# A change to a kernel

A Trainium2 kernel in raw Bass. Each change is traced through the code before it is run; then its result is given, and at the end why.

## The inputs

The reference program's inputs, by name, type and shape:

~~~text
x: float32 [4, 512, 256]
ctx_1024: float32 [4, 64, 256]
L0_attn_q_weight: float32 [256, 16, 16]
L0_attn_v_weight: float32 [256, 16, 16]
L0_attn_out_w: float32 [256, 256]
L0_attn_out_b: float32 [256]
L0_xattn_Wq: float32 [256, 1024]
L0_xattn_bq: float32 [1024]
L0_xattn_Wk: float32 [256, 1024]
L0_xattn_bk: float32 [1024]
L0_xattn_Wv: float32 [256, 1024]
L0_xattn_bv: float32 [1024]
L0_xattn_Wo: float32 [1024, 256]
L0_xattn_bo: float32 [256]
L0_ffn_Ws: float32 [256, 8]
L0_ffn_bs: float32 [8]
L0_ffn_W1: float32 [8, 256, 1024]
L0_ffn_b1: float32 [8, 1024]
L0_ffn_W2: float32 [8, 1024, 256]
L0_ffn_b2: float32 [8, 256]
~~~

## The kernel

This version passes the check below. Parts that the changes do not touch are left out, as marked.

~~~python
def build_program(nc, A, out):
    import concourse.bass as bass
    from concourse import mybir
    from concourse.alu_op_type import AluOpType as ALU
    from contextlib import ExitStack
    import numpy as np
    F32, F32R, BF16 = mybir.dt.float32, mybir.dt.float32r, mybir.dt.bfloat16
    I32, U32 = mybir.dt.int32, mybir.dt.uint32
    ACT = mybir.ActivationFunctionType
    AX = mybir.AxisListType
    P = 128
    T, B, D = A["x"].shape
    ROWS = T * B
    NT = ROWS // P
    NJ = B // P
    MC = D // P
    HS = A["L0_attn_q_weight"].shape[1]
    HD = D // HS
    CB, CK, _ = A["ctx_1024"].shape
    HX = 16
    DK = A["L0_xattn_Wq"].shape[1] // HX
    HK = HX * CK
    NC = HX * DK // P
    E = A["L0_ffn_Ws"].shape[1]
    CAP = ROWS // E
    F = A["L0_ffn_W1"].shape[2]
    FC = F // P
    NH = CAP // P
    PAIRS = [(0, 1), (0, 2), (0, 3), (2, 3), (1, 3), (1, 2)]
# ... lines 30 to 35 stand in the diff
    out_rows = out.rearrange("t (j p) d -> p (t j) d", p=P)
    out_flat = out.rearrange("t b d -> (t b) d")
    xn3_dram = nc.dram_tensor("xn3_rows", (ROWS, D), F32, kind="Internal").ap()
    xn3_tiles = xn3_dram.rearrange("(i p) d -> p i d", p=P)
    ctx_rows = A["ctx_1024"].rearrange("b k d -> (b k) d").rearrange("(a p) d -> p a d", p=P)
    chunked = lambda w: w.rearrange("(c p) n -> p c n", p=P)
    wq_s = chunked(A["L0_attn_q_weight"].rearrange("m h d -> m (h d)"))
    wv_s = chunked(A["L0_attn_v_weight"].rearrange("m h d -> m (h d)"))
    ow_s = chunked(A["L0_attn_out_w"])
    class At:
        def __init__(self, i, o, size):
            self.i, self.o, self.size = i, o, size
            self.n = i * size + o
        def __add__(self, k):
            return At(self.i, self.o + k, self.size)
        def within(self, count):
            return not isinstance(self.n, int) or 0 <= self.n < count
        @property
        def slot(self):
            return self.o % 2
        @property
# ... lines 57 to 61 left out
    def wait(eng, sem, value):
        if isinstance(value, int) and value <= 0:
            return
        eng.wait_ge(sem, value)
    class Order:
        def __init__(self, eng, sem):
            self.eng, self.sem, self.base, self.k = eng, sem, 0, 0
        def __call__(self, ins):
            self.k += 1
            ins.then_inc(self.sem, 1)
            self.eng.wait_ge(self.sem, self.base + self.k)
        def enter(self, i, links):
            self.before, self.links = self.base + self.k, links
            self.base, self.k = self.before + i * links, 0
        def leave(self, rounds):
            assert self.k == self.links, f"{self.k} links in the loop's body"
            self.base, self.k = self.before + rounds * self.links, 0
    ctx = ExitStack()
    with ctx:
        sem = lambda name: ctx.enter_context(nc.semaphore(name))
        def region(tensors, stack=None):
            got = [(stack or ctx).enter_context(nc.sbuf_tensor(n, s, d)) for n, s, d in tensors]
            return got if len(got) > 1 else got[0]
        def overlay(*sets):
            def size(tensors):
                return sum(int(np.prod(s[1:])) * (2 if d == BF16 else 4) for _, s, d in tensors)
            order = sorted(range(len(sets)), key=lambda k: size(sets[k]))
            got = {}
            for k in order[:-1]:
                with ExitStack() as turn:
                    got[k] = [turn.enter_context(nc.sbuf_tensor(n, s, d)) for n, s, d in sets[k]]
            got[order[-1]] = [ctx.enter_context(nc.sbuf_tensor(n, s, d)) for n, s, d in sets[order[-1]]]
            return [got[k] for k in range(len(sets))]
        ident, mask16 = region([("ident", [P, P], F32), ("mask16", [P, P], F32)])
        blk_ones, blk_tri = region([("blk_ones", [P, P], BF16), ("blk_tri", [P, P], BF16)])
        one_col = region([("one_col", [P, 2], F32)])
        neg_half = region([("neg_half", [P, NT], F32)])
        eps_col, warm = region([("eps_col", [P, 1], F32), ("warm", [P, 1], F32)])
        bias_cols, b1_cols = region([("bias_cols", [P, 3 * NC], F32), ("b1_cols", [P, E * FC], F32)])
        bo_bc, ws_sb, bs_bc = region([("bo_bc", [P, D], F32), ("ws_sb", [P, MC, E], F32), ("bs_bc", [P, E], F32)])
        stats, mv, rstd = region([("stats", [P, NT, 6], F32), ("mv", [P, NT, 2], F32), ("rstd", [P, NT], F32)])
        nmean = region([("nmean", [P, NT], F32)])
# ... lines 104 to 110 stand in the diff
        nmean3, neg_one = region([("nmean3", [P, 2], F32), ("neg_one", [P, 1], F32)])
        kT = region([("kT", [P, 2, CB * CK], F32)])
        (X,), (onehot, iota_rep, xg) = overlay(
            [("X", [P, NT, D], F32)],
            [("onehot", [P, 2, P, NT], BF16), ("iota_rep", [P, P, NT], BF16), ("xg", [P, 2, NH, D], F32)])
        (V_T,), (h_hi, h_lo) = overlay(
            [("V_T", [P, NC, CB, CK], F32)],
            [("h_hi", [P, FC, CAP], F32R), ("h_lo", [P, FC, CAP], F32R)])
        (G_hi, G_lo), (W1_hi, W1_lo), (_, W1_raw) = overlay(
            [("G_hi", [P, MC, CB, HK], F32R), ("G_lo", [P, MC, CB, HK], F32R)],
            [("W1_hi", [P, MC, 4, F], F32R), ("W1_lo", [P, MC, 4, F], F32R)],
            [("beside1", [P, MC, 4, F], F32), ("W1_raw", [P, MC, 4, F], F32)])
        (H_hi, H_lo), attn, (W2_hi, W2_lo), (_, W2_raw) = overlay(
            [("H_hi", [P, CB, NC, D], F32R), ("H_lo", [P, CB, NC, D], F32R)],
            [("xn1", [P, T, D], F32), ("xnT", [P, MC, T, P], F32), ("q", [P, 2, T, D], F32),
             ("dif0", [P, NP, D], F32), ("sq", [P, NP, D], F32), ("acc", [P, T, D], F32),
             ("wqa", [P, MC, D], F32), ("wva", [P, MC, D], F32),
             ("owa", [P, MC, D], F32), ("owT", [P, MC, D], F32), ("Nw", [P, MC, D], F32),
             ("MTs", [P, MC, P], F32), ("dist", [P, NP, HS], F32),
             ("Wk", [P, MC, HK], F32), ("ctx_sb", [P, 2, D], F32), ("bias_raw", [3 * NC, P], F32),
             ("b1_raw", [E * FC, P], F32),
             ("outb_bc", [P, D], F32), ("Wq", [P, MC, HK], F32)],
            [("W2_hi", [P, 4, FC, D], F32R), ("W2_lo", [P, 4, FC, D], F32R)],
            [("beside2", [P, 4, FC, D], F32), ("W2_raw", [P, 4, FC, D], F32)])
        (xn1, xnT, q, dif0, sq, acc, wqa, wva, owa, owT, Nw, MTs, dist, Wk, ctx_sb,
         bias_raw, b1_raw, outb_bc, Wq) = attn
        dif = [dif0[:], Wq[:].rearrange("p a n -> p (a n)")[:, 0:NP * D].rearrange("p (a n) -> p a n", a=NP)]
        (WqT, mixT, _, ctxT, Wv, Wo), late, ffn = overlay(
            [("WqT", [P, NC, D], F32), ("mixT", [P, MC, T, P], F32), ("room", [P, 2 * D], F32),
             ("ctxT", [P, MC, CB * CK], F32), ("Wv", [P, MC, HK], F32),
             ("Wo", [P, NC, D], F32)],
            [("prob", [P, 2, HX, CK], F32), ("xn2", [P, 2, D], F32), ("xT_hi", [P, 2, MC, P], F32R),
# ... lines 143 to 157 stand in the diff
        q_banks = ctx.enter_context(nc.psum_tensor("q_banks", [P, T, D], F32))
        banks += [q_banks[:, 2 * m:2 * m + 2].rearrange("p a n -> p (a n)") for m in range(2)]
        banks += [bank(i) for i in range(4, 8)]
        ex = banks[7][:, 0:(NP + 1) * HS].rearrange("p (a h) -> p a h", h=HS)
        den = banks[7][:, 128:128 + T * HS].rearrange("p (a h) -> p a h", h=HS)
        rden = banks[7][:, 256:256 + T * HS].rearrange("p (a h) -> p a h", h=HS)
        ld_x = [sem(f"ld_x{j}") for j in range(NJ)]
        ld = {n: sem(f"ld_{n}") for n in ("cols", "ctx", "wqa", "attw", "outb", "small", "wq", "wk", "wv")}
        xn3_stored = sem("xn3_stored")
        x2_stored = sem("x2_stored")
        ident_ready, mask_ready, consts_ready, ones_ready = (
            sem(n) for n in ("ident_ready", "mask_ready", "consts_ready", "ones_ready"))
        pool_order, dve_order = sem("pool_order"), sem("dve_order")
        full = [sem(f"full{b}") for b in range(8)]
        cols_ready, ctxT_ready, owT_ready, MT_ready, Nw_ready = (
            sem(n) for n in ("cols_ready", "ctxT_ready", "owT_ready", "MT_ready", "Nw_ready"))
        WqT_ready, bq_placed, kv_ready = (
            sem(n) for n in ("WqT_ready", "bq_placed", "kv_ready"))
        G_hi_ready, G_ready = (sem(n) for n in ("G_hi_ready", "G_ready"))
        V_ready = sem("V_ready")
        H_hi_ready, H_ready = sem("H_hi_ready"), sem("H_ready")
# ... lines 179 to 230 left out
        def bank_free(what):
# ... lines 232 to 234 left out
            return banks[b]
        def bank_full(eng, what):
            b, n, _ = where[what]
            eng.wait_ge(full[b], n + 1)
            return banks[b]
# ... lines 240 to 247 left out
        def bias_load(eng, k, name):
            eng.dma_start(bias_raw[k * NC:(k + 1) * NC, :], A[name].rearrange("(c p) -> c p", p=P)).then_inc(ld["cols"], 16)
        def row_broadcast(ap, n):
            return ap.rearrange("(a n) -> a n", a=1).to_broadcast([P, n])
# ... lines 252 to 266 left out
        def pool_constants(pool, order):
# ... lines 268 to 272 left out
            g.affine_select(out=ident[:], in_=ident[:], compare_op=ALU.not_equal, fill=1.0, base=0,
                            pattern=[[-1, P]], channel_multiplier=1).then_inc(ident_ready, 1)
        def pool_tables(pool, order):
# ... lines 276 to 278 left out
            order(g.affine_select(out=m16, in_=m16, compare_op=ALU.is_ge, fill=0.0, base=0,
                                  pattern=[[-HD, P // HD], [0, HD]], channel_multiplier=1))
            g.affine_select(out=m16, in_=m16, compare_op=ALU.is_ge, fill=0.0, base=HD - 1,
                            pattern=[[HD, P // HD], [0, HD]], channel_multiplier=-1).then_inc(mask_ready, 1)
        def pool_more_tables(pool, order):
# ... lines 284 to 286 left out
            order(g.affine_select(out=b16, in_=b16, compare_op=ALU.is_ge, fill=0.0, base=0,
                                  pattern=[[-NT, E], [0, NT]], channel_multiplier=1))
            order(g.affine_select(out=b16, in_=b16, compare_op=ALU.is_ge, fill=0.0, base=NT - 1,
                                  pattern=[[NT, E], [0, NT]], channel_multiplier=-1))
            order(g.affine_select(out=blk_tri[:], in_=blk_ones[:], compare_op=ALU.is_gt, fill=0.0, base=0,
                                  pattern=[[1, P]], channel_multiplier=-1))
            g.memset(one_col[:], 1.0)
            g.memset(trials_f[:, :, 0], 0.0)
            for r in range(SEARCHES):
                ins = g.memset(trials_f[:, r, 1:2], float(4 ** (SEARCHES - 1 - r)))
            order(ins)
            g.tensor_scalar(trials_f[:, :, 2], trials_f[:, :, 1], 2.0, None, ALU.mult)
            g.tensor_scalar(trials_f[:, :, 3], trials_f[:, :, 1], 3.0, None, ALU.mult).then_inc(consts_ready, 1)
        def pool_part1(pool, order):
            g = nc.gpsimd
            def inverse_std(tiles, var_ready, n, done):
                pool.wait_ge(var_ready, n)
                order(g.tensor_scalar(rstd[:, tiles], mv[:, tiles, 1], EPS, None, ALU.add))
                k = len(range(*tiles.indices(NT)))
                order(g.tensor_tensor(rstd[:, tiles], rstd[:, tiles], neg_half[:, 0:k], ALU.pow))
                order(g.tensor_tensor(nmean[:, tiles], mv[:, tiles, 0], rstd[:, tiles], ALU.mult))
                g.tensor_scalar(nmean[:, tiles], nmean[:, tiles], -1.0, None, ALU.mult).then_inc(done, 1)
# ... lines 309 to 315 left out
            for s in range(NJ):
                if s >= 1:
                    pool.wait_ge(scaled, s)
                    g.tensor_tensor(acc[:], acc[:], q[:, (s - 1) % 2], ALU.add).then_inc(mixed, 1)
                pool.wait_ge(xn1_ready, T * (s + 1))
                g.tensor_tensor(X[:, s::NJ, :], X[:, s::NJ, :],
                                outb_bc[:].unsqueeze(1).to_broadcast([P, T, D]), ALU.add).then_inc(xb_ready, 1)
# ... lines 323 to 331 left out
        def pair_sums(eng, w, order):
            order(eng.tensor_tensor(acc[:, 0:4:3, :], w[:, 0:3:2, :], w[:, 1:4:2, :], ALU.add))
            order(eng.tensor_tensor(acc[:, 1:3, :], w[:, 5:6, :].to_broadcast([P, 2, D]), w[:, 4:0:-3, :], ALU.add))
            order(eng.tensor_tensor(acc[:, 0:4:3, :], acc[:, 0:4:3, :], w[:, 2:5:2, :], ALU.add))
            return eng.tensor_tensor(acc[:, 1:3, :], acc[:, 1:3, :], w[:, 0:4:3, :], ALU.subtract)
# ... lines 337 to 439 left out
        def dve_part1(dve, order):
            v = nc.vector
            def statistics(j, var_ready):
                for t in range(T):
                    ins = v.bn_stats(stats[:, t * NJ + j, :], X[:, t * NJ + j, :])
                order(ins)
                for t in range(T):
                    ins = v.bn_aggr(mv[:, t * NJ + j, :], stats[:, t * NJ + j, :])
                ins.then_inc(var_ready, 1)
            def low_parts(c):
                for h in range(2):
                    ps = bank_full(dve, f"G{c}{h}")
                    dve.wait_ge(G_hi_ready, 2 * c + h + 1)
                    v.scalar_tensor_tensor(out=of_head(G_lo, c, h), in0=by_chunk(ps), scalar=DK ** -0.5,
                                           in1=raw(of_head(G_hi, c, h)), op0=ALU.mult,
                                           op1=ALU.subtract).then_inc(G_ready, 1)
            def WqT_evac(k):
                ps = v3(bank_full(dve, f"WqT{k}")[:], 2)
                for c in range(2):
                    ins = v.tensor_scalar(WqT[:, 2 * k + c, 0:D - 1], ps[:, c, 0:D - 1], ps[:, c, D - 1:D], None,
                                          ALU.subtract)
                ins.then_inc(WqT_ready, 1)
            def add_residual(j):
                dve.wait_ge(xb_ready, j + 1)
                for m in range(2):
                    ps = bank_full(dve, f"y{j}{m}")
                    rows = X[:, 2 * m * NJ + j:(2 * m + 1) * NJ + j + 1:NJ, :]
                    v.tensor_tensor(rows, v3(ps[:], 2), rows, ALU.add).then_inc(x1_ready, 1)
# ... lines 468 to 470 left out
            def scale(j):
                dve.wait_ge(summed, j + 1)
                v.tensor_tensor(by_head(acc[:]), by_head(acc[:]),
                                rden.rearrange("p a h -> p (a h)").unsqueeze(2).to_broadcast([P, T * HS, HD]),
                                ALU.mult).then_inc(scaled, 1)
            by_head = lambda ap: ap.rearrange("p a (h d) -> p (a h) d", d=HD)
            def differences(s):
# ... lines 478 to 481 left out
                v.tensor_tensor(w[:, 0:3], q_banks[:, 1:4], Q[:, 0:1].to_broadcast([P, 3, D]), ALU.subtract)
                v.tensor_tensor(w[:, 3:5], q_banks[:, 3:4].to_broadcast([P, 2, D]), Q[:, 2:0:-1], ALU.subtract)
                v.tensor_tensor(w[:, 5:6], q_banks[:, 2:3], Q[:, 1:2], ALU.subtract).then_inc(dif_ready, 1)
            def distances(s):
# ... lines 486 to 488 left out
                v.tensor_reduce(dist[:].rearrange("p a h -> p (a h)"),
                                sq[:].rearrange("p a (h d) -> p (a h) d", d=HD), AX.X, ALU.add).then_inc(dist_ready, 1)
            def weigh(s):
                dve.wait_ge(ex_ready, s + 1)
                for t, first, step in ((0, 0, 1), (1, 4, 1), (2, 1, 2), (3, 2, 1)):
                    ins = v.tensor_reduce(den[:, t], ex[:, first:first + 2 * step + 1:step].rearrange("p a h -> p h a"),
                                          AX.X, ALU.add)
                order(ins)
                order(v.tensor_scalar(den, den, 1.0, None, ALU.add))
                order(v.reciprocal(rden, den))
                v.tensor_scalar(rden[:, 2:4], rden[:, 2:4], -1.0, None, ALU.mult)
                w = dif[s % 2]
                v.tensor_tensor(by_head(w), by_head(w),
                                ex[:, 0:NP].rearrange("p a h -> p (a h)").unsqueeze(2).to_broadcast([P, NP * HS, HD]),
                                ALU.mult).then_inc(weighted, 1)
            for j in range(NJ):
                dve.wait_ge(ld_x[j], 16)
                statistics(j, var1_ready)
                if j == 1:
                    dve.wait_ge(mask_ready, 1)
                    ps = bank_full(dve, "MT")
                    v.tensor_tensor(MTs[:], v3(ps[:, 0:MC * P], MC), mask16[:].unsqueeze(1).to_broadcast([P, MC, P]),
                                    ALU.mult).then_inc(MT_ready, 1)
            differences(0)
            dve.wait_ge(cols_ready, 1)
            v.tensor_copy(WqT[:, :, D - 1], bias_cols[:, 0:NC]).then_inc(bq_placed, 1)
            WqT_evac(0)
            distances(0)
            WqT_evac(1)
            weigh(0)
# ... lines 519 to 525 stand in the diff
                    add_residual(s - 2)
                if s < NJ:
                    differences(s)
                    if s == 1:
                        low_parts(low[0])
                        low = low[1:]
                    scale(s - 1)
                    if s >= 2:
                        statistics2(s - 2)
                    distances(s)
                    weigh(s)
                if s < NJ - 1:
                    for c in low:
                        low_parts(c)
                    continue
                low_parts(low[0])
                if s == NJ - 1:
                    dve.wait_ge(weighted, NJ)
                    dve.wait_ge(full[1], where[f"M{NJ - 2}1"][1] + 1)
                    pair_sums(v, dif[s % 2], order).then_inc(summed, 1)
                    scale(s)
                    dve.wait_ge(scaled, NJ)
                    v.tensor_tensor(acc[:], acc[:], q[:, s % 2], ALU.add).then_inc(mixed, 1)
                add_residual(s - 1)
                statistics2(s - 1)
                for c in low[1:]:
# ... lines 552 to 681 left out
        LEAD_T, LEAD, LAG = 3, 2, 1
        steps = lambda a, b: [At(0, k, NJ) for k in range(a, b)]
        DONE = LAG + 1
# ... lines 685 to 687 left out
        def run_steps(step, H_chunk=None, H_before=H_BEFORE):
            for nth, k in enumerate(STEPS):
                for c in H_before[nth] if H_chunk and k in H_STEPS else ():
                    H_chunk(c)
                step(k)
        def sc(slot):
            return [banks[2 * slot], banks[2 * slot + 1]]
# ... lines 695 to 715 left out
        def dve_H(dve):
            def H_chunk(c):
                for m in range(2):
                    ps = bank_full(dve, f"H{c}{m}")
                    dve.wait_ge(H_hi_ready, 2 * c + m + 1)
                    nc.vector.tensor_tensor(H_lo[:, 2 * m:2 * m + 2, c], v3(ps[:], 2), raw(H_hi[:, 2 * m:2 * m + 2, c]),
                                            ALU.subtract).then_inc(H_ready, 1)
# ... lines 723 to 735 left out
        def pe_step(pe, k):
            t = nc.tensor
            nxt, new, cur, done = k + LEAD_T, k + LEAD, k, k + (-DONE)
# ... lines 739 to 741 left out
            if cur.within(NT):
# ... lines 743 to 746 left out
                for g in range(2):
                    if k is H_STEPS[-1] and g == 1:
                        pe.wait_ge(H_ready, 2 * NC - 1)
                    for c in range(4):
                        o = (4 * g + c) * P
                        mm = t.transpose(banks[4 + g][:, c * P:(c + 1) * P], flat[:, o:o + P], ident[:])
                    mm.then_inc(PT_full, 1)
            if nxt.within(NT):
# ... lines 755 to 757 left out
                for m in range(MC):
                    mm = t.transpose(banks[6][:, m * P:(m + 1) * P], xn2[:, s, m * P:(m + 1) * P], ident[:])
            if done.within(NT):
# ... lines 761 to 764 left out
                for m in range(MC):
                    mm = t.transpose(banks[6][:, D + m * P:D + (m + 1) * P], xn3[:, s, m * P:(m + 1) * P], ident[:])
            mm.then_inc(T_full, 1)
            if new.within(NT):
                s, n, b = new.slot, new.n, new.group
# ... lines 770 to 777 left out
            if cur.within(NT):
# ... lines 779 to 782 left out
                for g in range(2):
                    pe.wait_ge(PT_ready, 2 * n + g + 1)
                    for c in range(4 * g, 4 * g + 4):
                        mm = product3(banks[7][:, 0:D], PT_hi[:, s, c], PT_lo[:, s, c], H_hi[:, b, c], H_lo[:, b, c],
                                      c == 0, c == NC - 1)
            if done.within(NT):
# ... lines 789 to 792 left out
                for m in range(MC):
                    mm = t.matmul(banks[7][:, bass.ds(D + n * E, E)], xn3T[:, s, m], ws_sb[:, m],
# ... lines 795 to 799 left out
        def act_step(act, k, H_chunk):
            a = nc.scalar
            ahead, nxt, new, cur, old, done = k + LEAD_T + 1, k + LEAD_T, k + LEAD, k, k + (-LAG), k + (-DONE)
            if cur.within(NT):
                s, n = cur.slot, cur.n
                for g in range(2):
                    act.wait_ge(PT_full, 2 * n + g + 1)
                    a.activation(PT_hi[:, s, 4 * g:4 * g + 4], v3(banks[4 + g][:], 4), ACT.Copy).then_inc(PT_hi_ready, 1)
            if done.within(NT):
                s, n = done.slot, done.n
                act.wait_ge(T_full, n + DONE + LEAD_T + 1)
                a.activation(xn3T[:, s], v3(banks[6][:, D:2 * D], MC), ACT.Copy).then_inc(xn3T_ready, 1)
            if nxt.within(NT):
# ... lines 813 to 815 left out
                a.activation(xT_hi[:, s], v3(banks[6][:, 0:D], MC), ACT.Copy).then_inc(xT_hi_ready, 1)
# ... lines 817 to 821 left out
            for nth in halves_at(k):
                W_high(act, nth)
# ... lines 824 to 829 left out
            if new.within(NT):
                s, n = new.slot, new.n
# ... lines 832 to 835 left out
        def pool_step(pool, k, order):
            g = nc.gpsimd
            nxt, old, normed = k + LEAD_T, k + (-LAG), k + 1
            if old.within(NT):
                s, n = old.slot, old.n
                pool.wait_ge(var3_ready, n + 1)
                order(g.tensor_tensor(rstd3[:, s:s + 1], mv3[:, s, 1:2], eps_col[:], ALU.add))
                g.tensor_tensor(nmean3[:, s:s + 1], mv3[:, s, 0:1], neg_one[:], ALU.mult)
                order(g.tensor_tensor(rstd3[:, s:s + 1], rstd3[:, s:s + 1], neg_half[:, 0:1], ALU.pow))
                g.tensor_tensor(nmean3[:, s:s + 1], nmean3[:, s:s + 1], rstd3[:, s:s + 1],
                                ALU.mult).then_inc(rstd3_ready, 1)
            if normed.within(NT):
                s, n = normed.slot, normed.n
                pool.wait_ge(rsum_ready, n + 1)
                g.tensor_tensor(prob[:, s], prob[:, s], rsum[:, s].unsqueeze(2).to_broadcast([P, HX, CK]),
                                ALU.mult).then_inc(prob_ready, 1)
            if nxt.within(NT):
                n = nxt.n
                pool.wait_ge(xn2_ready, n + 1)
                g.tensor_tensor(X[:, n, :], X[:, n, :], bo_bc[:], ALU.add).then_inc(x1b_ready, 1)
            for nth in halves_at(k):
                W_low(pool, nth)
        PLACES = 4
        W1_loaded, W2_loaded = ([sem(f"{w}_loaded{p}") for p in range(PLACES)] for w in ("W1", "W2"))
        W1_hi_ready, W2_hi_ready, W1_ready, W2_ready, W1_late, W2_late = (
            sem(n) for n in ("W1_hi_ready", "W2_hi_ready", "W1_ready", "W2_ready", "W1_late", "W2_late"))
        def load_W1(sp, e):
            sp.dma_start(W1_raw[:, :, e % PLACES],
                         A["L0_ffn_W1"][e].rearrange("(c p) f -> p c f", p=P)).then_inc(W1_loaded[e % PLACES], 16)
        def load_W2(sp, e):
            sp.dma_start(W2_raw[:, e % PLACES],
                         A["L0_ffn_W2"][e].rearrange("(c p) d -> p c d", p=P)).then_inc(W2_loaded[e % PLACES], 16)
        def half(nth):
            e, j = nth // 4, nth % 4
# ... lines 870 to 878 stand in the diff
            if j < 2:
                act.wait_ge(scores_full, NJ * (e + 1))
                act.wait_ge(W1_loaded[p], 16)
                nc.scalar.activation(W1_hi[:, part, p], W1_raw[:, part, p], ACT.Copy).then_inc(W1_hi_ready, 1)
            else:
                act.wait_ge(out_full, NJ * (e + 1))
                act.wait_ge(W2_loaded[p], 16)
                nc.scalar.activation(W2_hi[:, p, part], W2_raw[:, p, part], ACT.Copy).then_inc(W2_hi_ready, 1)
        def W_low(pool, nth):
            e, j, part = half(nth)
            p = e % PLACES
            W, hi, lo, hi_ready, ready = ((W1_raw, W1_hi, W1_lo, W1_hi_ready, W1_ready) if j < 2 else
                                          (W2_raw, W2_hi, W2_lo, W2_hi_ready, W2_ready))
            at = (slice(None), part, p) if j < 2 else (slice(None), p, part)
            pool.wait_ge(hi_ready, 2 * e + j % 2 + 1)
            nc.gpsimd.tensor_tensor(lo[at], W[at], raw(hi[at]), ALU.subtract).then_inc(ready, 1)
        def dve_step(dve, k, order):
            v = nc.vector
            nxt, new, cur, old, normed = k + LEAD_T, k + LEAD, k, k + (-LAG), k + 1
            if old.within(NT):
                s, n = old.slot, old.n
                dve.wait_ge(out_full, n + 1)
                dve.wait_ge(x1b_ready, n + 1)
                v.tensor_tensor(X[:, n, :], banks[7][:, 0:D], X[:, n, :], ALU.add).then_inc(x2_ready, 1)
                dve.wait_ge(x2_ready, n + 1)
            def PT_low():
                for g in range(2):
                    dve.wait_ge(PT_hi_ready, 2 * cur.n + g + 1)
                    c = slice(4 * g, 4 * g + 4)
                    v.tensor_tensor(PT_lo[:, cur.slot, c], v3(banks[4 + g][:], 4), raw(PT_hi[:, cur.slot, c]),
                                    ALU.subtract).then_inc(PT_ready, 1)
            if not new.within(NT):
# ... lines 911 to 915 left out
                if normed.within(NT):
                    dve.wait_ge(exp_ready, normed.n + 1)
                    order(v.tensor_reduce(sums[:, normed.slot], prob[:, normed.slot], AX.X, ALU.add))
                    v.reciprocal(rsum[:, normed.slot], sums[:, normed.slot]).then_inc(rsum_ready, 1)
            else:
                if normed.within(NT):
                    dve.wait_ge(exp_ready, normed.n + 1)
                    last = v.tensor_reduce(sums[:, normed.slot], prob[:, normed.slot], AX.X, ALU.add)
# ... lines 924 to 933 left out
            if nxt.within(NT):
                s, n = nxt.slot, nxt.n
                dve.wait_ge(xT_hi_ready, n + 1)
                v.tensor_tensor(xT_lo[:, s], v3(banks[6][:, 0:D], MC), raw(xT_hi[:, s]), ALU.subtract).then_inc(xT_ready, 1)
            if new.within(NT):
                s, n = new.slot, new.n
# ... lines 940 to 945 left out
                for g in range(2):
# ... lines 947 to 949 left out
                    ins = v.tensor_tensor(prob[:, s, hs], ps, mx[:, s, hs].unsqueeze(2).to_broadcast([P, 8, CK]),
                                          ALU.subtract)
                ins.then_inc(shifted, 1)
# ... lines 953 to 965 left out
        def pe_part2(pe):
            pe.wait_ge(ones_ready, 1)
            pe.wait_ge(ld["small"], 48)
            run_steps(lambda k: pe_step(pe, k), H_chunk=pe_H(pe))
        def act_part2(act):
            H_of = act_H(act)
            def H_chunk(c):
                for nth, chunks in enumerate(H_BEFORE_ACT):
                    if c == chunks[0]:
                        act.wait_ge(rstd2_ready, nth + 1)
                        wait(act, T_full, nth - 1)
                        if nth < 2:
                            nc.scalar.activation(xn2[:, nth, D - 1:D], one_col[:, nth:nth + 1], ACT.Copy)
                        nc.scalar.activation(xn2[:, nth % 2, 0:D - 1], X[:, nth, 0:D - 1], ACT.Identity,
                                             bias=nmean[:, nth:nth + 1], scale=rstd[:, nth:nth + 1]).then_inc(xn2_ready, 1)
                H_of(c)
            run_steps(lambda k: act_step(act, k, H_chunk), H_chunk=H_chunk, H_before=H_BEFORE_ACT)
        def dve_part2(dve, order):
            run_steps(lambda k: dve_step(dve, k, order), H_chunk=dve_H(dve))
        def pool_part2(pool, order):
            pool.wait_ge(ld["small"], 48)
            run_steps(lambda k: pool_step(pool, k, order))
        shifted3, exp3_ready, probs_ready, keysT_full, count_full, count_ready = (
            sem(n) for n in ("shifted3", "exp3_ready", "probs_ready", "keysT_full", "count_full",
                             "count_ready"))
        ranks_ready, offsets_full, pos_ready, posT_full, vals_split = (
            sem(n) for n in ("ranks_ready", "offsets_full", "pos_ready", "posT_full", "vals_split"))
# ... lines 993 to 1002 stand in the diff
            else:
                eng.wait_ge(W2_late, e - PLACES + 2)
        def dve_part3(dve, order):
            v = nc.vector
            dve.wait_ge(logits_full, DONE)
            order(v.tensor_tensor(logits[:], v3(banks[7][:, D:D + NT * E], NT),
                                  bs_bc[:].unsqueeze(1).to_broadcast([P, NT, E]), ALU.add))
            order(v.tensor_reduce(rowmax[:], logits[:], AX.X, ALU.max))
            v.tensor_tensor(logits[:], logits[:], rowmax[:].unsqueeze(2).to_broadcast([P, NT, E]),
                            ALU.subtract).then_inc(shifted3, 1)
            dve.wait_ge(exp3_ready, 1)
            order(v.tensor_reduce(rowmax[:], logits[:], AX.X, ALU.add))
            order(v.reciprocal(rowmax[:], rowmax[:]))
# ... lines 1016 to 1040 stand in the diff
            v.tensor_tensor_scan(rank_gt[:], ones_f[:], gt[:], 0.0, ALU.mult, ALU.add)
            order(v.tensor_tensor_scan(rank_eq[:], ones_f[:], eq[:], 0.0, ALU.mult, ALU.add))
            v.tensor_copy(cnt[:, 0:1], rank_gt[:, P - 1:P])
            v.tensor_copy(cnt[:, 1:2], rank_eq[:, P - 1:P]).then_inc(ranks_ready, 1)
            dve.wait_ge(offsets_full, 1)
            order(v.tensor_copy(offs[:, 0:3], banks[1][:, 8:11]))
            order(v.tensor_tensor(offs[:, 1:2], offs[:, 1:2], offs[:, 2:3], ALU.add))
            v.scalar_tensor_tensor(out=rank_gt[:], in0=rank_gt[:], scalar=offs[:, 0:1], in1=gt[:], op0=ALU.add, op1=ALU.mult)
            order(v.scalar_tensor_tensor(out=rank_eq[:], in0=rank_eq[:], scalar=offs[:, 1:2], in1=eq[:],
                                         op0=ALU.add, op1=ALU.mult))
            v.tensor_tensor(keys[:], rank_gt[:], rank_eq[:], ALU.add).then_inc(pos_ready, 1)
            dve.wait_ge(posT_full, 1)
            posT = v3(banks[0][:, 0:P], E)
            order(v.tensor_scalar(second[:], posT, P + 0.5, None, ALU.is_ge))
            order(v.scalar_tensor_tensor(out=posm[:], in0=second[:], scalar=-float(P), in1=posT, op0=ALU.mult, op1=ALU.add))
            dve.wait_ge(vals_split, 1)
            split_vals(0, 1, order)
        def split_vals(a, b, order):
            v = nc.vector
            both = second[:, a:b].unsqueeze(3).to_broadcast([P, b - a, NT, NV])
            order(v.tensor_tensor(vals_h[:, a:b, :, 1], vals[:, a:b], both, ALU.mult))
            v.tensor_tensor(vals_h[:, a:b, :, 0], vals[:, a:b], vals_h[:, a:b, :, 1], ALU.subtract)
        def act_part3(act):
            act.wait_ge(shifted3, 1)
# ... lines 1065 to 1071 stand in the diff
            pool.wait_ge(x2_stored, 16 * NT // NJ)
            pool.wait_ge(out_full, NT)
            g.iota(iota_rep[:], pattern=[[1, P], [0, NT]], base=1, channel_multiplier=0,
                   allow_small_or_imprecise_dtypes=True).then_inc(iota_ready, 1)
            g.iota(vals[:, :, :, 0], pattern=[[0, E], [1, NT]], base=0, channel_multiplier=0,
                   allow_small_or_imprecise_dtypes=True)
            order(g.iota(vals[:, :, :, 1], pattern=[[0, E], [0, NT]], base=0, channel_multiplier=1,
                         allow_small_or_imprecise_dtypes=True))
            pool.wait_ge(probs_ready, 1)
            order(g.tensor_copy(vals[:, :, :, 2], probs[:]))
            order(g.tensor_tensor(rest[:], probs[:], vals[:, :, :, 2], ALU.subtract))
            order(g.tensor_copy(vals[:, :, :, 3], rest[:]))
            order(g.tensor_tensor(rest[:], rest[:], vals[:, :, :, 3], ALU.subtract))
            g.tensor_copy(vals[:, :, :, 4], rest[:]).then_inc(vals_split, 1)
        def pe_part3(pe):
            t = nc.tensor
            pe.wait_ge(probs_ready, 1)
            t.transpose(banks[0][:, 0:P], flat3(probs[:]), ident[:]).then_inc(keysT_full, 1)
            for r in range(SEARCHES):
                pe.wait_ge(count_ready, r + 1)
                t.matmul(banks[1][:, 0:3], blk_ones[:], cnt[:], start=True, stop=True).then_inc(count_full, 1)
            pe.wait_ge(ranks_ready, 1)
            t.matmul(banks[1][:, 8:10], blk_tri[:], cnt[:, 0:2], start=True, stop=True)
            t.matmul(banks[1][:, 10:11], blk_ones[:], cnt[:, 0:1], start=True, stop=True).then_inc(offsets_full, 1)
            pe.wait_ge(pos_ready, 1)
            t.transpose(banks[0][:, 0:P], keys[:], ident[:]).then_inc(posT_full, 1)
# ... lines 1098 to 1106 left out
        def sp_part4(sp):
# ... lines 1108 to 1111 left out
            for e in range(PLACES, E):
                sp.wait_ge(up_full, (FC // 2) * (e - PLACES + 1))
                load_W1(sp, e)
                sp.wait_ge(down_full, NH * (e - PLACES + 1))
                load_W2(sp, e)
        def pe_part4(pe):
            t = nc.tensor
            def list_of(x):
                pe.wait_ge(onehot_ready, x.n + 1)
                wait(pe, gates_ready, x.n)
                for i in range(NT):
                    mm = t.matmul(banks[5][:, 0:NH * NV], onehot[:, x.slot, :, i],
                                  vals_h[:, x.n, i].rearrange("p h v -> p (h v)"), start=i == 0, stop=i == NT - 1)
                mm.then_inc(list_full, 1)
            for k in EXPERTS:
# ... lines 1127 to 1129 left out
                if cur.within(E):
                    e, s = cur.n, cur.slot
                    pe.wait_ge(xgT_ready, e + 1)
                    p = e % PLACES
                    wait_W1(pe, e)
                    for f in range(FC):
                        bank = banks[f // 2]
# ... lines 1137 to 1140 left out
                        for m in range(MC):
                            mm = product3(o, W1_hi[:, m, p, fs], W1_lo[:, m, p, fs], xgT_hi[:, s, m], xgT_lo[:, s, m],
# ... lines 1143 to 1145 left out
                if nxt.within(E):
# ... lines 1147 to 1149 left out
                    for m in range(MC):
                        for h in range(NH):
                            mm = t.transpose(banks[4][:, m * CAP + h * P:m * CAP + (h + 1) * P],
                                             xg[:, s, h, m * P:(m + 1) * P], ident[:])
                    mm.then_inc(xgT_full, 1)
                for h in range(NH):
                    if cur.within(E):
# ... lines 1157 to 1160 left out
                        for f in range(FC):
# ... lines 1162 to 1164 left out
                            mm = product3(banks[6 + h][:, 0:D], h_hi[:, f, hs], h_lo[:, f, hs], W2_hi[:, p, f], W2_lo[:, p, f],
# ... lines 1166 to 1169 left out
        def act_part4(act):
            a = nc.scalar
            for k in EXPERTS:
                nxt, cur = k + 1, k
                if cur.within(E):
                    e = cur.n
                    for g in range(FC // 2):
# ... lines 1177 to 1179 left out
                        for f in (2 * g, 2 * g + 1):
                            ins = a.activation(hbuf[:, g % 2, f % 2], banks[g][:, (f % 2) * CAP:(f % 2 + 1) * CAP],
                                               ACT.Gelu_apprx_tanh, bias=b1_cols[:, e * FC + f:e * FC + f + 1])
                        ins.then_inc(gelu_ready, 1)
                if nxt.within(E):
# ... lines 1185 to 1187 left out
                    a.activation(xgT_hi[:, s], v3(banks[4][:], MC), ACT.Copy).then_inc(xgT_hi_ready, 1)
                if cur.within(E) and PLACES <= (k + 3).n < E:
                    e = (k + 3).n
                    p = e % PLACES
# ... lines 1192 to 1197 left out
        def pool_part4(pool, order):
            g = nc.gpsimd
            for k in EXPERTS:
# ... lines 1201 to 1210 left out
                                             bounds_check=ROWS - 1, oob_is_err=False).then_inc(gathered[s], 16)
                if cur.within(E):
                    e = cur.n
                    if e == 0:
                        pool.wait_ge(x2_stored, 16 * NT // NJ)
                    for h in range(NH):
                        pool.wait_ge(yg_ready, NH * e + h + 1)
                        if h == 0:
                            wait(pool, added, 16 * NH * e)
                        g.indirect_dma_start(out_flat, bass.IndirectOffsetOnAxis(ap=idx[:, e, h:h + 1], axis=0),
                                             ybuf[:, h], None, bounds_check=ROWS - 1, oob_is_err=True,
                                             compute_op=ALU.add).then_inc(added, 16)
            pool.wait_ge(added, 16 * NH * E)
        def dve_part4(dve, order):
            v = nc.vector
            dve.wait_ge(iota_ready, 1)
            def outputs(e):
                for h in range(NH):
                    dve.wait_ge(down_full, NH * e + h + 1)
                    dve.wait_ge(b2_loaded, 16)
                    wait(dve, added, 16 * NH * e)
# ... lines 1232 to 1238 stand in the diff
                                             (W2_raw, W2_hi, W2_lo, W2_hi_ready, W2_late))
                dve.wait_ge(hi_ready, 2 * (e + 1))
                at = (slice(None), slice(None), p) if layer == 1 else (slice(None), p)
                v.tensor_tensor(lo[at], W[at], raw(hi[at]), ALU.subtract).then_inc(late, 1)
            def onehot_of(x):
                wait(dve, list_full, x.n - 1)
                v.tensor_tensor(onehot[:, x.slot], posm[:, x.n].unsqueeze(1).to_broadcast([P, P, NT]), iota_rep[:],
                                ALU.is_equal).then_inc(onehot_ready, 1)
            for k in EXPERTS:
                nxt2, nxt, cur = k + 2, k + 1, k
                if not cur.within(E):
                    if nxt2.n == 1:
                        split_vals(1, E, order)
                    onehot_of(nxt2)
                if cur.within(E):
                    e = cur.n
                    for g_ in range(FC // 2):
                        n = (FC // 2) * e + g_
                        dve.wait_ge(gelu_ready, n + 1)
                        if g_ == 0:
                            wait(dve, down_full, NH * e)
                        fs = slice(2 * g_, 2 * g_ + 2)
                        v.tensor_copy(h_hi[:, fs], hbuf[:, g_ % 2]).then_inc(h_hi_ready, 1)
                        dve.wait_ge(h_hi_ready, n + 1)
                        v.tensor_tensor(h_lo[:, fs], hbuf[:, g_ % 2], raw(h_hi[:, fs]), ALU.subtract).then_inc(h_ready, 1)
                if nxt.within(E):
                    e, s = nxt.n, nxt.slot
                    dve.wait_ge(xgT_hi_ready, e + 1)
                    v.tensor_tensor(xgT_lo[:, s], v3(banks[4][:], MC), raw(xgT_hi[:, s]), ALU.subtract).then_inc(xgT_ready, 1)
                if nxt2.within(E) and cur.within(E):
                    onehot_of(nxt2)
                if cur.within(E):
                    for layer, e in LOW_AT[cur.n][:1]:
                        W_low_late(layer, e)
                if nxt2.within(E):
                    e, s = nxt2.n, nxt2.slot
                    dve.wait_ge(list_full, e + 1)
                    order(v.tensor_copy(list_sb[:, s], v3(banks[5][:, 0:NH * NV], NH)))
                    v.scalar_tensor_tensor(out=idx[:, e], in0=list_sb[:, s, :, 0], scalar=float(P), in1=list_sb[:, s, :, 1],
                                           op0=ALU.mult, op1=ALU.add).then_inc(idx_ready, 1)
                    v.tensor_reduce(gates[:, e], list_sb[:, s, :, 2:NV], AX.X, ALU.add).then_inc(gates_ready, 1)
                if cur.within(E):
                    for layer, e in LOW_AT[cur.n][1:]:
# ... lines 1282 to 1330 left out
~~~

## The check

Each version is built for the chip and then run in the instruction-level simulator with its race detector on. The run must end, and the outputs must be finite and agree with the reference within bounds. A version can fail by a data race, a semaphore race, a deadlock, NaN or inf, wrong values, a read of memory that it has not written, or a refusal by the build. The simulator fills memory that was never written with NaN and refuses most reads of bytes that still belong to an earlier tile.

## Change 1, to the kernel above

~~~diff
--- before.py
+++ after.py
@@ -30,6 +30,8 @@
     NP = len(PAIRS)
     NBITS = 30
     SEARCHES = NBITS // 2
+    LOW_BITS = 14
+    HIGH_ROUNDS = (NBITS - LOW_BITS) // 2
     EPS = 1e-5
     NV = 5
     x_rows = A["x"].rearrange("t (j p) d -> p (t j) d", p=P)
@@ -104,7 +106,9 @@
         stats3, mv3, rstd3 = region([("stats3", [P, 2, 6], F32), ("mv3", [P, 2, 2], F32), ("rstd3", [P, 2], F32)])
         mx, sums, rsum = region([("mx", [P, 2, HX], F32), ("sums", [P, 2, HX], F32), ("rsum", [P, 2, HX], F32)])
         gates, idx = region([("gates", [P, E, NH], F32), ("idx", [P, E, NH], U32)])
-        trials_f, trials_i = region([("trials_f", [P, SEARCHES, 4], F32), ("trials_i", [P, SEARCHES, 4], I32)])
+        trials_f = region([("trials_f", [P, SEARCHES, 4], F32)])
+        masks, bits, high, low = region([("masks", [P, 2], I32), ("bits", [P, 2, P], I32), ("high", [P, P], F32),
+                                         ("low", [P, P], F32)])
         probs = region([("probs", [P, E, NT], F32)])
         flags_all = region([("flags_all", [P, 3, P], BF16)])
         xn3T = region([("xn3T", [P, 2, MC, P], F32)])
@@ -143,15 +147,15 @@
              ("xT_lo", [P, 2, MC, P], F32R), ("xn3", [P, 2, D], F32),
              ("PT_hi", [P, 2, NC, P], F32R), ("PT_lo", [P, 2, NC, P], F32R)],
             [("xgT_hi", [P, 2, MC, CAP], F32R), ("xgT_lo", [P, 2, MC, CAP], F32R), ("hbuf", [P, 2, 2, CAP], F32),
-             ("ybuf", [P, 2, D], F32), ("keys", [P, P], F32), ("thr", [P, 1], I32), ("trial", [P, 4], I32),
-             ("base", [P, 4], I32), ("reached", [P, 1], F32), ("flags", [P, 3], F32), ("step_i", [P, 1], I32),
+             ("ybuf", [P, 2, D], F32), ("keys", [P, P], F32), ("thr", [P, 1], F32), ("trial", [P, 4], F32),
+             ("base", [P, 4], F32), ("reached", [P, 1], F32), ("flags", [P, 3], F32),
              ("cnt", [P, 3], BF16), ("gt", [P, P], F32),
              ("eq", [P, P], F32), ("rank_gt", [P, P], F32), ("rank_eq", [P, P], F32), ("ones_f", [P, P], F32),
              ("offs", [P, 4], F32), ("vals", [P, E, NT, NV], BF16), ("vals_h", [P, E, NT, NH, NV], BF16),
              ("posm", [P, E, NT], BF16), ("second", [P, E, NT], F32), ("list_sb", [P, 2, NH, NV], F32),
              ("rest", [P, E, NT], F32), ("b2_bc", [P, E, D], F32), ("logits", [P, NT, E], F32), ("rowmax", [P, NT], F32)])
         prob, xn2, xT_hi, xT_lo, xn3, PT_hi, PT_lo = late
-        (xgT_hi, xgT_lo, hbuf, ybuf, keys, thr, trial, base, reached, flags, step_i, cnt, gt, eq,
+        (xgT_hi, xgT_lo, hbuf, ybuf, keys, thr, trial, base, reached, flags, cnt, gt, eq,
          rank_gt, rank_eq, ones_f, offs, vals, vals_h, posm, second, list_sb, rest, b2_bc, logits, rowmax) = ffn
         bank = lambda i: ctx.enter_context(nc.psum_tensor(f"bank{i}", [P, 512], F32))
         banks = [bank(0), bank(1)]
@@ -519,7 +523,8 @@
             WqT_evac(2)
             WqT_evac(3)
             dve.wait_ge(consts_ready, 1)
-            v.tensor_copy(trials_i[:], trials_f[:]).then_inc(ones_ready, 1)
+            v.memset(masks[:, 0:1], ((1 << NBITS) - 1) ^ ((1 << LOW_BITS) - 1))
+            v.memset(masks[:, 1:2], (1 << LOW_BITS) - 1).then_inc(ones_ready, 1)
             for s in range(1, NJ + 1):
                 low = LOW_PARTS_AT[s]
                 if 2 <= s < NJ:
@@ -870,9 +875,7 @@
             W = slice(j, j + 1) if j < 2 else slice((j - 2) * FC // 2, (j - 1) * FC // 2)
             return e, j, W
         def halves_at(k):
-            if NJ <= k.n < NT:
-                return (k.n - NJ,)
-            return (NT - NJ, NT - NJ + 1) if k.n == NT else ()
+            return (k.n - NJ,) if NJ <= k.n < NT else ()
         def W_high(act, nth):
             e, j, part = half(nth)
             p = e % PLACES
@@ -993,10 +996,10 @@
         iota_ready = sem("iota_ready")
         flat3 = lambda ap: ap.rearrange("p a b -> p (a b)")
         def wait_W1(eng, e):
-            if e < PLACES:
+            if e < PLACES - 1:
                 eng.wait_ge(W1_ready, 2 * (e + 1))
             else:
-                eng.wait_ge(W1_late, e - PLACES + 1)
+                eng.wait_ge(W1_late, e - PLACES + 2)
         def wait_W2(eng, e):
             if e < PLACES - 1:
                 eng.wait_ge(W2_ready, 2 * (e + 1))
@@ -1016,25 +1019,41 @@
             v.tensor_tensor(probs[:].rearrange("p e i -> p i e"), logits[:],
                             rowmax[:].unsqueeze(2).to_broadcast([P, NT, E]), ALU.mult).then_inc(probs_ready, 1)
             v.memset(ones_f[:], 1.0)
-            order(v.tensor_copy(trial[:], trials_i[:, 0]))
             dve.wait_ge(keysT_full, 1)
-            order(v.tensor_copy(keys[:], banks[0][:, 0:P]))
+            dve.wait_ge(ones_ready, 1)
+            patterns = banks[0][:, 0:P].bitcast(I32)
+            order(v.tensor_tensor(bits[:, 0], patterns, masks[:, 0:1].to_broadcast([P, P]), ALU.bitwise_and))
+            order(v.tensor_copy(high[:], bits[:, 0]))
+            tried, searched = trials_f[:, 0], high[:]
             for r in range(SEARCHES):
-                for b in range(3):
-                    ins = v.tensor_scalar(flags_all[:, b], keys[:], trial[:, b + 1:b + 2].bitcast(F32), None,
-                                          ALU.is_ge, ALU.add, accum_out=cnt[:, b:b + 1])
+                for b in range(1, 4):
+                    ins = v.tensor_scalar(flags_all[:, b - 1], searched, tried[:, b:b + 1], None, ALU.is_ge, ALU.add,
+                                          accum_out=cnt[:, b - 1:b])
                 ins.then_inc(count_ready, 1)
-                if r + 1 < SEARCHES:
-                    v.tensor_tensor(base[:], trial[:, 0:1].to_broadcast([P, 4]), trials_i[:, r + 1], ALU.bitwise_or)
+                new = r + 1 in (HIGH_ROUNDS, SEARCHES)
+                if r == 0:
+                    v.tensor_tensor(bits[:, 1], patterns, masks[:, 1:2].to_broadcast([P, P]), ALU.bitwise_and)
+                if r == 1:
+                    v.tensor_copy(low[:], bits[:, 1])
+                if not new and r not in (0, HIGH_ROUNDS):
+                    v.tensor_scalar(base[:], trials_f[:, r + 1], trial[:, 0:1], None, ALU.add)
+                known = trials_f[:, r + 1] if r in (0, HIGH_ROUNDS) else base[:]
                 dve.wait_ge(count_full, r + 1)
                 order(v.tensor_scalar(flags[:], banks[1][:, 0:3], CAP - 0.5, None, ALU.is_ge, ALU.add,
                                       accum_out=reached[:]))
-                order(v.tensor_tensor(step_i[:], reached[:], trials_f[:, r, 1:2], ALU.mult))
-                if r + 1 < SEARCHES:
-                    order(v.tensor_tensor(trial[:], base[:], step_i[:].to_broadcast([P, 4]), ALU.bitwise_or))
+                step = trials_f[:, r, 1:2]
+                if not new:
+                    order(v.scalar_tensor_tensor(out=trial[:], in0=step.to_broadcast([P, 4]), scalar=reached[:], in1=known,
+                                                 op0=ALU.mult, op1=ALU.add))
+                    tried = trial
                 else:
-                    order(v.tensor_tensor(thr[:], trial[:, 0:1], step_i[:], ALU.bitwise_or))
-            t_f = thr[:].bitcast(F32)
+                    order(v.scalar_tensor_tensor(out=thr[:], in0=step, scalar=reached[:], in1=tried[:, 0:1],
+                                                 op0=ALU.mult, op1=ALU.add))
+                if r + 1 == HIGH_ROUNDS:
+                    order(v.scalar_tensor_tensor(out=keys[:], in0=high[:], scalar=thr[:], in1=low[:],
+                                                 op0=ALU.subtract, op1=ALU.add))
+                    tried, searched = trials_f[:, r + 1], keys[:]
+            t_f = thr[:]
             dve.wait_ge(xn3_stored, 16 * NT + 16)
             v.tensor_scalar(gt[:], keys[:], t_f, None, ALU.is_gt)
             order(v.tensor_scalar(eq[:], keys[:], t_f, None, ALU.is_equal))
@@ -1065,7 +1084,7 @@
             nc.scalar.activation(logits[:], logits[:], ACT.Exp).then_inc(exp3_ready, 1)
             act.wait_ge(exp3_ready, 1)
             nc.scalar.activation(rstd[:, 0:1], rstd[:, 0:1], ACT.Gelu_apprx_tanh)
-            for nth in range(NT - NJ + 2, 4 * PLACES):
+            for nth in range(NT - NJ, 4 * PLACES):
                 W_high(act, nth)
         def pool_part3(pool, order):
             g = nc.gpsimd
@@ -1232,7 +1251,7 @@
                     v.tensor_tensor(ybuf[:, h], banks[6 + h][:, 0:D], b2_bc[:, e], ALU.add).then_inc(y_ready, 1)
                     dve.wait_ge(y_ready, NH * e + h + 1)
                     v.tensor_scalar(ybuf[:, h], ybuf[:, h], gates[:, e, h:h + 1], None, ALU.mult).then_inc(yg_ready, 1)
-            LOW_AT = [[(2, 3)], [(1, 4)], [(2, 4)], [(1, 5)], [(2, 5), (1, 6)], [(2, 6), (1, 7)], [(2, 7)], []]
+            LOW_AT = [[(1, 3)], [(2, 3)], [(1, 4), (2, 4)], [(1, 5)], [(2, 5), (1, 6)], [(2, 6), (1, 7)], [(2, 7)], []]
             def W_low_late(layer, e):
                 p = e % PLACES
                 W, hi, lo, hi_ready, late = ((W1_raw, W1_hi, W1_lo, W1_hi_ready, W1_late) if layer == 1 else
~~~

### Trace

1. Hunks in order.
   - a: adds LOW_BITS = 14 and HIGH_ROUNDS = (30-14)//2 = 8.
   - b: drops `trials_i`, adds persistent `masks`, `bits`, `high`, `low`.
   - c: `thr`, `trial`, `base` become F32 and `step_i` goes.
   - d: part 1 sets two mask words in place of the int copy and still increments `ones_ready`.
   - e: `halves_at` loses the k.n == NT case (nth 12, 13).
   - f: `wait_W1` switches to `W1_late` from e = 3.
   - g: the threshold search becomes two float searches over split bits; banks 0 and 1, `count_ready`, `count_full`.
   - h: `act_part3` starts at nth 12.
   - i: `LOW_AT` gains (1,3) and moves (2,3) and (1,4).

2. Sizes. The code implies T=4, D=256, E=8, NT=16, NJ=4, NC=8, CK=64, CB=4, FC=8, CAP=256, NH=2, with HS taken as 16. Overlays in bytes per partition: X 16384, h 16384, G 65536, H 65536 (the attn set is 64896), last set 32768 (ffn about 31450). Sum: 196608.

3. Persistent bytes after the change.
   - Tables through `nmean`: 512+512+512+8+64+8+96+256+1024+64+32+384+128+64+64 = 3728.
   - stats3 to rsum: 456, giving 4184. gates, idx: 128, giving 4312. trials_f: 240, giving 4552.
   - New four: 8+1024+512+512 = 2056, giving 6608.
   - probs 512, flags_all 768, xn3T 2048, nmean3 and neg_one 12, kT 2048, giving 11996.

   The total is 208604. The Trainium skill on SBUF gives about 208 KiB usable, so about 4,200 remain. Rounding each of some forty small tensors to 32 bytes costs at most about 1.3 KB. It fits.

4. Does dropping `step_i` move something onto live bytes? The ffn set overlays `late`: xn3 spans 14336 to 16384. keys begins at 14336, and by declared sizes thr to cnt end near 14906, inside xn3 slot 0 as before. gt starts a little earlier and is written after `dve.wait_ge(xn3_stored, 16 * NT + 16)`. ones_f stays in PT_hi. Nothing written before that wait enters a new region, and keys is now written later than before.

5. Masks. 0x3FFFC000 has 16 significant bits and 16383 has 14, so both survive even a float immediate. The second memset carries `ones_ready`, and part 3 has `dve.wait_ge(ones_ready, 1)` before the first read; VectorE is a strict FIFO, so the first memset is done too. PE's `pe.wait_ge(ones_ready, 1)` still follows DVE's wait on `consts_ready`. trials_f, now read directly, was written by Pool before that same wait.

6. Operands. `patterns` is a PSUM fp32 region seen as I32, the only PSUM input; the mask is an SBUF broadcast; the output is SBUF I32. Bitwise mode passes raw bits. `tensor_copy(high, bits[:, 0])` converts multiples of 2^14 below 2^30, at most 16 significant bits, so it is exact. low is below 2^14, exact.

7. Search by hand. trials_f[:, r] = [0, s, 2s, 3s], s = 4^(14-r).
   - r=0: s=2^28; flags are tested against trials_f[:,0]; bits[:,1] is written. known = trials_f[:,1]; trial = s*reached + [0, 2^26, 2*2^26, 3*2^26].
   - r=1: low is copied from bits[:,1], written before the ordered flags and trial of r=0. base = trials_f[:,2] + trial[:,0:1]; the next trial = step*reached + base.
   - r=4: the same form, s=2^20.
   - r=7: s=2^14, r+1=8 so `new`; thr = step*reached + trial[:,0:1]. known is base, unused. keys = (high - thr) + low, ordered; tried = trials_f[:,8], s=4096.
   - r=8: base is skipped, known = trials_f[:,9]; the prefix restarts at 0.
   - r=14: s=1, `new`, the final thr. No index reaches 15 in trials_f, since the r+1 reads are guarded by `not new` or by r in (0, 8).

8. Does fp32 lose key bits? high-thr is a multiple of 2^14 and adding low can need 30 bits, so large values round. Entries with equal high give low exactly. Higher ones are at least 2^14, and rounding is monotone, so they stay above every trial, which is below 2^14. Lower ones are at most -1. Hence counts, `gt` and `eq` against `t_f` agree with comparing the original patterns. Probabilities lie in [0,1], and 1.0 is 0x3F800000, under 2^30.

9. Hazards inside the loop. base is written unordered, then `order(v.tensor_scalar(flags...))` follows on the same FIFO before it is read, so its completion is covered. trial is overwritten after base has read it, with an ordered flags op between. cnt is rewritten only after `count_full` r+1. bits[:,1] reads bank 0 while PE writes bank 1; PE's next bank 0 write is `pe.wait_ge(pos_ready, 1)`. No collision arises.

10. Weights. `halves_at` gives nth 0..11 for k.n 4..15: Act and Pool cover experts 0 to 2. Pool's W1_ready ends at 6, and `wait_W1` asks at most 2*(2+1) = 6. Act in part 3 does nth 12..15. nth 12 and 13 wait for scores_full 16 and W1_loaded[3], a load earlier awaited in part 2, and raise W1_hi_ready from 6 to 8. nth 14 and 15 are as before.

11. Late halves. LOW_AT in order for layer 1: 3, 4, 5, 6, 7, so W1_late 1..5; `e - PLACES + 2` asks 1 for e=3, 2 for e=4, 5 for e=7. For layer 2: 3, 4, 5, 6, 7, unchanged. W_low_late(1,3) waits W1_hi_ready 8, reached in Act's part 3, so the low part covers both halves written.

12. Could the moves deadlock? (1,3) runs at cur 0, needed by PE at expert 3. (2,3) moves to cur 1, still before expert 3's down product. (1,4) moves to cur 2 and needs Act's round for k=1, whose load needs only expert 0's up product; PE wants it at expert 4. (2,4) goes to the end of cur 2 and needs expert 0's down product. Nothing these wait for needs DVE at cur 2 or later, on the printed lines. Lines 1192 to 1197, Act's late high parts, are left out.

13. Does reloading place 3 overtake the late low part? `load_W1` for e=7 waits up_full of expert 3. PE's expert 3 waits W1_late 1, which follows DVE's read of W1_raw place 3. W1_lo and W1_raw share bytes, and the in-place subtract runs element by element at equal addresses, the form Pool used before.

14. Name clash: `low` in dve_part1 is assigned there, so it is local and does not touch the tensor that dve_part3 reads. trials_i and step_i appear in no remaining printed line.

15. Weighing: no fault was found. The riskiest new access is W1_lo of place 3 being written late by DVE and read by PE; `eng.wait_ge(W1_late, e - PLACES + 2)` closes it. Residual doubt sits in the left-out Act lines and in the roughly 4 KiB of space margin. The forecast is a pass.

Verdict before the run: it passes the check (chance of passing: 87 in 100).

### Result

The version passed the check.

## Why change 1 passed

A near version failed with a data race:

~~~text
RaceCondition: Single-core race (core 0)
WRITE(bits) without proper synchronization with prior op READ(xn3) that updates xn3_stored to 272, but this WRITE only waited on xn3_stored >= 256. The prior op is SDMA packets on HWDGE queue of SP (qSPDynamicHW) engines 0,1,2,3,4,5,6,7,8,9,10,11,12,13,14,15 (#37 on engine 0).
Prior Instruction I-131 :  SP DMACopy wait:S[xn3_stored]>=256 out=[dt.float32@xn3_rows_set+491520:[[256, 128], [1, 256]]] in=[dt.float32@xn3_set+256:[[512, 128], [1, 256]]] queue=qSPDynamicHW mode=Copy oob_is_err=True cce_op=AluOpType.bypass single_packet=False ant_dge_precooked=True  update:S[xn3_stored]+=16
[cut]
~~~

From that version to this one:

~~~diff
--- before.py
+++ after.py
@@ -108,5 +108,6 @@
         gates, idx = region([("gates", [P, E, NH], F32), ("idx", [P, E, NH], U32)])
         trials_f = region([("trials_f", [P, SEARCHES, 4], F32)])
-        masks = region([("masks", [P, 2], I32)])
+        masks, bits, high, low = region([("masks", [P, 2], I32), ("bits", [P, 2, P], I32), ("high", [P, P], F32),
+                                         ("low", [P, P], F32)])
         probs = region([("probs", [P, E, NT], F32)])
         flags_all = region([("flags_all", [P, 3, P], BF16)])
@@ -148,6 +149,5 @@
             [("xgT_hi", [P, 2, MC, CAP], F32R), ("xgT_lo", [P, 2, MC, CAP], F32R), ("hbuf", [P, 2, 2, CAP], F32),
              ("ybuf", [P, 2, D], F32), ("keys", [P, P], F32), ("thr", [P, 1], F32), ("trial", [P, 4], F32),
-             ("base", [P, 4], F32), ("reached", [P, 1], F32), ("flags", [P, 3], F32), ("bits", [P, 2, P], I32),
-             ("high", [P, P], F32), ("low", [P, P], F32),
+             ("base", [P, 4], F32), ("reached", [P, 1], F32), ("flags", [P, 3], F32),
              ("cnt", [P, 3], BF16), ("gt", [P, P], F32),
              ("eq", [P, P], F32), ("rank_gt", [P, P], F32), ("rank_eq", [P, P], F32), ("ones_f", [P, P], F32),
@@ -156,5 +156,5 @@
              ("rest", [P, E, NT], F32), ("b2_bc", [P, E, D], F32), ("logits", [P, NT, E], F32), ("rowmax", [P, NT], F32)])
         prob, xn2, xT_hi, xT_lo, xn3, PT_hi, PT_lo = late
-        (xgT_hi, xgT_lo, hbuf, ybuf, keys, thr, trial, base, reached, flags, bits, high, low, cnt, gt, eq,
+        (xgT_hi, xgT_lo, hbuf, ybuf, keys, thr, trial, base, reached, flags, cnt, gt, eq,
          rank_gt, rank_eq, ones_f, offs, vals, vals_h, posm, second, list_sb, rest, b2_bc, logits, rowmax) = ffn
         bank = lambda i: ctx.enter_context(nc.psum_tensor(f"bank{i}", [P, 512], F32))
~~~

The change could most easily have broken at the first write of the search: `bits[:, 0]` is written right after the wait on `ones_ready`, well before `dve.wait_ge(xn3_stored, 16 * NT + 16)`, which is 272. The near version kept `bits`, `high` and `low` in the ffn set, which shares bytes with `late` and so with `xn3`.

By declared sizes, `xn3` covers bytes 14336 to 16384, with slot 1 from 15360. In the near version `bits` would start near 14900 and end near 15924, so even `bits[:, 0]` would reach into slot 1. Padding was not printed, but 32-byte rounding overlaps too. The message names this pair: WRITE(bits) against READ(xn3), SP's I-131 reading `xn3_set+256` (slot 1) for row 491520/256 = 1920, tile 15. That DMA raises `xn3_stored` to 272, while the write had only 256 behind it. The rule, from the message, is that an engine's write over a DMA's source must have that DMA's completion behind it; the skill's DMA page agrees that only the full increment means done.

The passing version keeps the three in a `region` with `masks`, outside the overlays: 2048 bytes that they share with no other tensor. Of the ffn buffers that start inside `xn3`, those still written early, `keys` to `cnt`, end near 14906 by declared sizes, inside slot 0. `gt`, which crosses 15360, follows the wait for 272.

On a chip. No chip run of this version is shown, and a pass in the simulator leaves that open.

The trace in hindsight. The forecast was right. Steps 3 and 4 decided it: step 3 counted `bits`, `high` and `low` as persistent, and step 4 set the early ffn writes against `xn3` and quoted the wait for 272. They were never joined, though: the trace did not say that the new buffers' place is what keeps them off slot 1, and step 15 ranked `W1_lo` as the riskiest access instead.

Step 7 is false in a detail: "The r+1 reads are guarded by `not new` or by r in (0, 8)". `tried, searched = trials_f[:, r + 1], keys[:]` is guarded by `r + 1 == HIGH_ROUNDS`, reading index 8. The conclusion about index 15 stands.

The pass settles the space margin and, for this simulator run, the left-out Act lines that step 12 left open.

To carry over. When a change adds scratch buffers that are written earlier than an existing wait, check whether their place overlays a buffer that a DMA still reads, slot by slot, and which count the write has behind it.
